# A change to a kernel

A Trainium2 kernel in raw Bass. Each change is traced through the code before it is run; then its result is given, and at the end why.

## The inputs

From the reference program:

~~~python
kernel_name = 'mk_gnn_preln_d2_gnn_r64_08cb88'
~~~

The reference program's inputs, by name, type and shape:

~~~text
x: float32 [10000, 512]
src: int32 [2500]
dst: int32 [2500]
edge_attr_20: float32 [2500, 20]
edge_attr_3: float32 [2500, 3]
edge_weight: float32 [2500]
L0_gnn_W_in2f_s: float32 [128, 128]
L0_gnn_W_in2f_v: float32 [128, 128]
L0_gnn_Wf1: float32 [20, 128]
L0_gnn_bf1: float32 [128]
L0_gnn_Wf2: float32 [128, 768]
L0_gnn_bf2: float32 [768]
L0_gnn_W1_s: float32 [256, 128]
L0_gnn_W1_v: float32 [256, 128]
L0_gnn_W2_s: float32 [128, 128]
L0_gnn_W2_v: float32 [128, 128]
L1_gnn_Wq: float32 [512, 512]
L1_gnn_bq: float32 [512]
L1_gnn_Wkv: float32 [1024, 512]
L1_gnn_bkv: float32 [1024]
L1_gnn_Wo: float32 [512, 512]
L1_gnn_bo: float32 [512]
~~~

## The kernel

This version passes the check below. Parts that the changes do not touch are left out, as marked.

~~~python
import math
import numpy as np
import concourse.bass as bass
from concourse import mybir
from contextlib import ExitStack
P = 128
N = 10000
E = 2500
D = 512
C = 128
H = 8
DH = D // H
NRBF = 20
NT = 20
EP = NT * P
G = P - 1
ROWS = EP + 1
KW = G * NT + 1
NHI = N // P + 1
Q = 4
NONE = N
NOROW = 30000
OFF = 20000
PEEL = 4
PEEL_A = 6
CH = 1024
FLAT = N * D // P
NCH = -(-FLAT // CH)
FIRST = 12
REST = NCH - FIRST - NT
EPS = 1e-5
Y0 = 1.0 / math.sqrt(4.0 * math.pi)
Y1 = math.sqrt(3.0 / (4.0 * math.pi))
BIG = 3.0e38
H_SCALE = 2.0 ** 11
W_TOP = 2.0 ** 14
EXPONENT = 0x7F800000
ONE_OVER = 254 << 23
def wait(eng, sem, n):
    if isinstance(n, int) and n <= 0:
        return
    eng.wait_ge(sem, n)
def dma_count(t, b):
    return 8 * (t - b) + 16
def apart(eng, made, *values):
    for v in values:
        if not isinstance(v, int):
            eng.lower_val(v)
    eng.wait_ge(made, 8)
def real(t):
    return not isinstance(t, int) or 0 <= t < NT
def chunk_width(c):
    return FLAT - c * CH if isinstance(c, int) and c == NCH - 1 else CH
def over_tiles(eng, lag, step, peel=PEEL):
    for tau in range(peel):
        step(tau, tau % 2)
    with eng.Fori(0, (NT - peel) // 2) as k:
        step(2 * k + peel, 0)
        step(2 * k + peel + 1, 1)
    for tau in range(NT, NT + lag):
        step(tau, tau % 2)
def gnn_kernel(nc, x, src_cols, edge_cols, f_t, rcut_cols, r_cols,
# ... lines 63 to 69 left out
    MID = EP // 2
    ALU = mybir.AluOpType
    ACT = mybir.ActivationFunctionType
    AX = mybir.AxisListType
    RC, RF = 1.0 / math.sqrt(C), 1.0 / math.sqrt(2 * C)
    SC_A = Y0 * RC * RF
    SC_B = Y1 / math.sqrt(3.0) * RC * RF
    SC_C = Y1 * RC * RF * RC
    SC_D = Y0 * RC * RF * RC
    SC_S2 = RC
    SCALE = 1.0 / math.sqrt(DH)
# ... lines 81 to 83 left out
    with ctx:
        def sb(name, shape, dt=f32):
            return ctx.enter_context(nc.sbuf_tensor(name, shape, dt))
        def pb(name, shape, dt=f32):
            return ctx.enter_context(nc.psum_tensor(name, shape, dt))
        def sem(name):
            return ctx.enter_context(nc.semaphore(name))
        def pair(name, shape, dt=f32):
            return [sb(f"{name}{b}", shape, dt) for b in range(2)]
        def sems(name):
            return [sem(f"{name}{b}") for b in range(2)]
        WT = sb("WT", [P, 4, EP])
        XO = sb("XO", [P, NT, D])
# ... lines 97 to 101 left out
        WA = sb("WA", [P, 4, 4, D])
# ... lines 103 to 117 left out
        vw_f = sb("vw_f", [P, EP // 2])
        rank_s, rank_d = sb("rank_s", [P, NT], i32), sb("rank_d", [P, NT], i32)
        sk_row = sb("sk_row", [P, EP])
        sk_f = sk_row[:, 0:KW + 1]
        dk_f = key_row[:, 0:KW + 1]
        ko_i, kn_i = sb("ko_i", [P, NT, 2], i32), sb("kn_i", [P, NT, 2], i32)
        sk_c, dk_c = sb("sk_c", [P, NT]), sb("dk_c", [P, NT])
        kn_f = sb("kn_f", [P, NT])
        cont = sb("cont", [P, NT])
        srow_i, drow_i = sb("srow_i", [P, NT], i32), sb("drow_i", [P, NT], i32)
        sx_i, dx_i, ds_i = sb("sx_i", [P, NT], i32), sb("dx_i", [P, NT], i32), sb("ds_i", [P, NT], i32)
        slot_i = sb("slot_i", [P, NT], i32)
        mask = pair("mask", [P, P])
        dist, lane = mask
        ident, upto, before = sb("ident", [P, P]), sb("upto", [P, P]), sb("before", [P, P])
        ident_b = sb("ident_b", [P, P], bf16)
        eps = sb("eps", [P, 1])
        half = sb("half", [P, 1])
        zero_row = sb("zero_row", [1, D])
        none_i = sb("none_i", [1, 2], i32)
        norow_i = XO[:, 5, 0:80].bitcast(i32)
        rcut = sb("rcut", [P, NT])
        r_sb, r_sq, u, ur = (sb(n, [P, NT, 3]) for n in ("r_sb", "r_sq", "u", "ur"))
        rn2, rn = sb("rn2", [P, NT]), sb("rn", [P, NT])
        st, mv = pair("st", [P, 12]), pair("mv", [P, 4])
        std, rstd, nb = pair("std", [P, 2]), pair("rstd", [P, 2]), pair("nb", [P, 2])
        h = pair("h", [P, D])
        hd = pair("hd", [P, C])
        hT = pair("hT", [P, 5 * C])
        M = pair("M", [P, 6, C])
        Pt = pair("Pt", [P, D])
        Dr = pair("Dr", [P, 3 * C])
        xg = pair("xg", [P, D])
        base = pair("base", [P, CH + 2 * H])
        qk, hs_o = sb("qk", [P, 2, D]), sb("hs_o", [P, 4, D])
        sz, se, sp = ([Dr[b][:, k * C:(k + 1) * C] for b in range(2)] for k in range(3))
        hTd, hTs = ([r.bitcast(f16).rearrange("p (part e) -> p part e", part=2) for r in rs] for rs in (
            [M[b][:, 0:4, :].rearrange("p k c -> p (k c)") for b in range(2)],
            [hT[b][:, 0:D] for b in range(2)]))
        hs = [hs_o[:, b, :] for b in range(2)]
        late = WT[:, :, :].rearrange("p k e -> p (k e)")[:, 4 * EP - 4 * D:]
        xd, xb = ([late[:, (2 * k + b) * D:(2 * k + b + 1) * D] for b in range(2)] for k in range(2))
        qs, ks = [qk[:, 0, :]] * 2, [qk[:, 1, :]] * 2
        td0, td1, ts0, ts1 = (sb(n, [P, 1], i32) for n in ("td0", "td1", "ts0", "ts1"))
        a_sb = pair("a_sb", [P, H])
        aT, mT, eT = pair("aT", [H, P]), pair("mT", [H, P]), pair("eT", [H, P])
        same = sk_f[0:H, :]
        same_back = before[0:H, :]
        ex = pair("ex", [P, H])
        va = [base[b][:, D:2 * D + H] for b in range(2)]
        vw = [vw_f[:, b * (D + H):(b + 1) * (D + H)] for b in range(2)]
        rden = pair("rden", [P, H])
        o_sb = [hs_o[:, 2 + b, :] for b in range(2)]
        oT = [base[b][:, 0:D] for b in range(2)]
        y = Pt
        banks = [pb(f"bank{i}", [P, 512]) for i in range(8)]
        uses = {"xa": 1, "pa": 1, "ra": 1, "ea": 2, "xb": 1, "xc": 1, "sc": 1, "oc": 1}
        idx_all = sb("idx_all", [P, 2 * sum(uses.values())], i32)
        idx, at = {}, 0
        for n, k in uses.items():
            idx[n] = [idx_all[:, at + b * k:at + (b + 1) * k] for b in range(2)]
            at += 2 * k
        w_parts = WT[:, :, :].rearrange("p k e -> p (k e)")[:, 0:12 * D].bitcast(f16)\
            .rearrange("p (w part k d) -> p w part k d", w=3, part=2, k=4)
        norm2, norm = sb("norm2", [P, 3]), sb("norm", [P, 3])
        pow2, inv2 = sb("pow2", [P, 3], i32), sb("inv2", [P, 3], i32)
        w_scale, descale = sb("w_scale", [P, 3]), sb("descale", [P, 3])
        squares = hs_o[:, :, :].rearrange("p k d -> p (k d)")
        ones = hs_o[:, 0, 0:P]
        free = WA[:, 0:3].rearrange("p w k d -> p (w k d)")
        class Sort:
            def __init__(s, name, keys, rank, hi_hot, lo_hot, hi_rows, earlier, sums, bank, same_keys, looked_up):
                s.keys, s.rank, s.hi_hot, s.lo_hot = keys, rank, hi_hot, lo_hot
                s.hi_rows, s.earlier = hi_rows.bitcast(f16)[:, 0:EP], earlier.bitcast(f16)[:, 0:EP]
                s.hi, s.lo = sb(name + "_hi", [P, NT], i32), sb(name + "_lo", [P, NT], i32)
                s.total, s.run = sums[0:NHI, 0, :], sums[0:NHI, 1, :]
                s.first = sums[0:NHI, 2, 0:P // 2].bitcast(f16)
                s.sum, s.start = sb(name + "_sum", [NHI, 1]), sb(name + "_start", [NHI, 1])
                s.count = sb(name + "_count", [P, NT])
                s.sums_bank, s.rows_bank = banks[bank], banks[bank + 1]
                s.same_keys, s.looked_up = same_keys, looked_up
                (s.v_hot, s.p_turn, s.s_turn, s.p_hist, s.s_hist, s.v_first,
                 s.p_same, s.v_same, s.p_rank, s.v_prod, s.v_rank) = (
                    sem(name + "_" + n) for n in ("v_hot p_turn s_turn p_hist s_hist "
                                                  "v_first p_same v_same p_rank v_prod v_rank").split())
        spare = XO[:, 5:10, :].rearrange("p a d -> p (a d)")[:, 80:].bitcast(bf16)
        by_src = Sort("src", key_col_i[:, :], rank_s,
                      spare[:, EP:EP + NT * NHI].rearrange("p (t c) -> p t c", t=NT),
                      spare[:, 0:EP].rearrange("p (t c) -> p t c", t=NT),
                      free[0:NHI, 0:EP], key_row[0:NHI, :], M[0],
                      0, [hT[b][:, 0:Q * P // 2].bitcast(bf16) for b in range(2)], h)
        by_dst = Sort("dst", edge_i[:, :, 0], rank_d,
                      free[:, 2 * EP:2 * EP + NT * NHI // 2].bitcast(bf16).rearrange("p (t c) -> p t c", t=NT),
                      vw_f[:, :].bitcast(bf16).rearrange("p (t c) -> p t c", t=NT),
                      free[0:NHI, EP:2 * EP], sk_row[0:NHI, :], M[1],
                      2, [Dr[b][:, 0:Q * P // 2].bitcast(bf16) for b in range(2)], Pt)
        sorts = (by_src, by_dst)
        ident_h = free[0:NHI, 12 * D - P // 2:12 * D].bitcast(f16)[:, 0:NHI]
        g_idx = {n: sem("g_idx_" + n) for n in uses}
        d_cols = sem("d_cols")
        d_wf, d_wl0, d_wl1 = sem("d_wf"), sem("d_wl0"), sem("d_wl1")
        d_init, d_bias = sem("d_init"), sem("d_bias")
        g_const = sem("g_const")
        v_const = sem("v_const")
        v_keys = sem("v_keys")
        v_unit, s_unit = sem("v_unit"), sem("s_unit")
        p_wv = sem("p_wv")
        p_pre, v_hid, s_soft, p_filt, s_filt = (
            sem(n) for n in ("p_pre", "v_hid", "s_soft", "p_filt", "s_filt"))
        base_in, base_out, v_base, g_base = sems("base_in"), sems("base_out"), sem("v_base"), sem("g_base")
        a_x = sems("a_x")
        av_mom, as_std, av_nb, as_h, av_hd, ap_T, as_hT, ap_X, av_M, ap_O, as_D, as_S, av_P = (
            sem(n) for n in ("av_mom", "as_std", "av_nb", "as_h", "av_hd", "ap_T",
                             "as_hT", "ap_X", "av_M", "ap_O", "as_D", "as_S", "av_P"))
        av_hdp = sem("av_hdp")
        a_scat = sems("a_scat")
        g_skey = sem("g_skey")
        d_sk, bv_sk = sem("d_sk"), sem("bv_sk")
        b_x, b_P = sems("b_x"), sems("b_P")
        bv_mask, bv_carry, bp_cum, bp_st, bv_neg, bv_pos, bs_exp, bs_ln, bv_sp, bp_s2, bv_x1, bv_s1, bv_xo = (
            sem(n) for n in ("bv_mask", "bv_carry", "bp_cum", "bp_st", "bv_neg", "bv_pos", "bs_exp", "bs_ln",
                             "bv_sp", "bp_s2", "bv_x1", "bv_s1", "bv_xo"))
        v_sorted = sem("v_sorted")
        b_x1c = sems("b_x1c")
        a_drec, g_table = sems("a_drec"), sem("g_table")
        g_ones = sem("g_ones")
        p_norm, s_norm, v_scale, s_w = (sem(n) for n in ("p_norm", "s_norm", "v_scale", "s_w"))
        d_dk, cg_src = sem("d_dk"), sem("cg_src")
        c_x, c_td, c_ts, c_xd, c_xs, c_out = (sems(n) for n in ("c_x", "c_td", "c_ts", "c_xd", "c_xs", "c_out"))
        (cv_stats, cv_mom, cs_std, cv_nb, cs_hd, cs_hs, cp_Td, cs_hTd, cv_hTd, cp_Ts, cs_hTs, cv_hTs,
         cp_q, cp_k, cp_v, cv_q, cv_k, cv_a, cp_aT, cs_aT, cv_fwd, cv_e, cp_E, cs_ex, cv_mask,
         cv_v, cv_carry, cv_vw, cp_cum, cv_den, cv_o, cp_oT, cs_oT, cp_y, cv_y, cg_y) = (
            sem("c_" + n) for n in (
                "stats mom std nb hd hs Td hTd_hi hTd_lo Ts hTs_hi hTs_lo q k v qs ks a aTp aTs fwd e E ex mask "
                "vs carry vw cum den o oTp oTs yp yv yg").split())
        def add_bias(eng, c, b, added):
            width = chunk_width(c)
            if not isinstance(c, int):
                apart(eng, g_const, dma_count(c, b))
            wait(eng, base_in[b], dma_count(c, b))
            k, w = max(width // D, 1), min(width, D)
            v = base[b][:, 0:width].rearrange("p (k d) -> p k d", k=k)
            eng.tensor_tensor(v, v, bo_rot[:, 0:w].unsqueeze(1).broadcast_to([P, k, w]), ALU.add)\
               .then_inc(added, 1)
        def high_rows(eng, s):
            for r in range(-(-NT // 8)):
                eng.wait_ge(s.p_turn, r + 1)
                w = min(8, NT - 8 * r) * P
                out, turned = s.hi_rows[:, 8 * P * r:8 * P * r + w], s.rows_bank[:, :].bitcast(bf16)[0:NHI, 0:w]
                if s is by_src:
                    eng.activation(out, turned, ACT.Copy).then_inc(s.s_turn, 1)
                else:
                    eng.tensor_copy(out, turned).then_inc(s.s_turn, 1)
        block = ctx.enter_context(nc.Block())
        @block.sync
        def _(sp_):
            eng = sp_
            eng.dma_start(edge_i[:, :, :], edge_cols).then_inc(d_cols, 16)
            eng.dma_start(key_col_i[:, :], src_cols).then_inc(d_cols, 16)
            eng.dma_start(f_sb, f_t).then_inc(d_wf, 16)
            eng.dma_start(wf1_sb[:, :], wf1).then_inc(d_wf, 16)
            eng.dma_start(bf1_sb[:, :], bf1).then_inc(d_wf, 16)
            eng.dma_start(wf2_sb[:, :, :], wf2).then_inc(d_wf, 16)
            eng.dma_start(bf2_sb[:, :], bf2).then_inc(d_wf, 16)
            eng.dma_start(rcut[:, :], rcut_cols).then_inc(d_wl0, 16)
            eng.dma_start(r_sb[:, :, :], r_cols).then_inc(d_wl0, 16)
            for dst, src in ((w_s_sb, w_s), (w_v_sb, w_v), (w1v_t_sb, w1v_t[0]), (w1vt_b_sb, w1v_t[1]),
                             (w2s_sb, w2s), (w2v_sb, w2v)):
                eng.dma_start(dst[:, :], src).then_inc(d_wl0, 16)
            eng.dma_start(w1s_sb[:, :, :], w1s).then_inc(d_wl0, 16)
            eng.dma_start(bo_rot[:, :], bass.AP(bo2.tensor, 0, [[0, P // 8], [D // 8, 8], [1, D]]))\
               .then_inc(d_bias, 16)
            eng.wait_ge(g_const, 8)
            eng.dma_start(psort[0:1, :], zero_row[:, :]).then_inc(d_init, 16)
            eng.dma_start(skey[0:1, :], none_i[:, 0:1]).then_inc(d_init, 16)
            eng.dma_start(drec[0:1, :], none_i[:, :]).then_inc(d_init, 16)
            eng.dma_start(table.rearrange("(p f) one -> p (f one)", p=P), norow_i).then_inc(d_init, 16)
            for dst, src in ((bq_sb, bq), (bk_sb, bk), (bv_sb, bv), (bo_sb, bo2[:, 0:D])):
                eng.dma_start(dst[:, :], src.partition_broadcast(P)).then_inc(d_bias, 16)
            def sorted_columns(rows, w, s):
                with nc.allow_non_contiguous_dma(reason="columns of keys"):
                    for k, dst in enumerate((ko_i, kn_i)):
                        eng.dma_start(dst[:, :, 0:w], bass.AP(rows.tensor, w * k, [[w, P], [w * G, NT], [1, w]]))\
                           .then_inc(s, 16)
            def base_load(c, b):
                w = chunk_width(c)
                wait(eng, base_out[b], dma_count(c - 2, b))
                eng.dma_start(base[b][:, 0:w], x_flat[:, bass.ds(c * CH, w)]).then_inc(base_in[b], 16)
            def base_store(c, b, added, n):
                w = chunk_width(c)
                wait(eng, added, n)
                eng.dma_start(out_flat[:, bass.ds(c * CH, w)], base[b][:, 0:w]).then_inc(base_out[b], 16)
            base_load(0, 0)
            base_load(1, 1)
            base_store(0, 0, g_base, 1)
            with eng.Fori(0, (FIRST - 2) // 2) as k:
                for b in range(2):
                    base_load(2 * k + 2 + b, b)
                    base_store(2 * k + 1 + b, 1 - b, g_base, 2 * k + 2 + b)
            def step_a(tau, b):
                if real(tau):
                    base_load(FIRST + tau, b)
                if isinstance(tau, int) and tau == 0:
                    base_store(FIRST - 1, 1, g_base, FIRST)
                elif real(tau - 1):
                    base_store(FIRST + tau - 1, 1 - b, v_base, tau)
                if isinstance(tau, int) and tau in (2, 4, 6):
                    eng.wait_ge(by_src.v_rank, NT // Q + 1)
                    eng.wait_ge(by_dst.v_rank, NT // Q + 1)
                    dst, src = ((wq_sb, wq), (wk_sb, wk), (wv_sb, wv))[tau // 2 - 1]
                    eng.dma_start(dst, src).then_inc(d_wl1, 16)
                if isinstance(tau, int) and tau == PEEL_A + 5:
                    eng.wait_ge(g_skey, 16 * NT)
                    eng.wait_ge(v_hid, EP // D + 2)
                    eng.wait_ge(p_filt, 4 * EP // D)
                    sorted_columns(skey, 1, d_sk)
                    eng.dma_start(src_keys, bass.AP(skey.tensor, 0, [[0, P], [1, KW + 1]])).then_inc(d_sk, 16)
            over_tiles(eng, 2, step_a, PEEL_A + 6)
            for b in range(2):
                eng.wait_ge(a_scat[b], 8 * NT)
            def step_b(tau, b):
                if real(tau):
                    wait(eng, bp_st, tau - 1)
                    eng.dma_start(Pt[b][:, :], psort[bass.ds(G * tau, P), :]).then_inc(b_P[b], 16)
                if isinstance(tau, int) and tau == 1:
                    eng.wait_ge(v_sorted, 1)
                    for q in range(2):
                        eng.wait_ge(a_drec[q], 8 * NT)
                    sorted_columns(drec, 2, d_dk)
                    eng.dma_start(records,
                                  bass.AP(drec.tensor, 0, [[0, P], [1, 2 * (KW + 1)]])).then_inc(d_dk, 16)
                    eng.wait_ge(d_wl1, 48)
                    eng.dma_start(wo_sb, wo).then_inc(d_wl1, 16)
                if isinstance(tau, int) and 0 <= tau - 2 < REST:
                    base_load(FIRST + NT + tau - 2, b)
                if isinstance(tau, int) and 0 <= tau - 3 < REST:
                    base_store(FIRST + NT + tau - 3, 1 - b, v_base, NT + tau - 2)
                if real(tau - 4):
                    t = tau - 4
                    if not isinstance(tau, int):
                        apart(eng, g_const, t + 1, t - 1)
                    wait(eng, bv_s1, t + 1)
                    wait(eng, bv_xo, t - 1)
                    eng.dma_start(x1c[bass.ds(P * t, P), :], XO[:, t, :]).then_inc(b_x1c[b], 16)
            over_tiles(eng, 4, step_b, REST + 4)
            for b in range(2):
                eng.wait_ge(base_out[b], 8 * NCH)
                eng.wait_ge(b_x1c[b], 8 * NT)
                eng.wait_ge(c_out[b], 8 * NT)
        @block.gpsimd
        def _(eng):
            eng.iota(dist[:, :], [[1, P]], base=0, channel_multiplier=-1,
                     allow_small_or_imprecise_dtypes=True).then_inc(g_const, 1)
            eng.memset(zero_row[:, :], 0.0).then_inc(g_const, 1)
            eng.memset(none_i[:, :], NONE).then_inc(g_const, 1)
            eng.memset(eps[:, :], EPS).then_inc(g_const, 1)
            eng.memset(half[:, :], 0.5).then_inc(g_const, 1)
            eng.memset(norow_i, NOROW).then_inc(g_const, 1)
            eng.iota(slot_i[:, :], [[P, NT]], base=0, channel_multiplier=1).then_inc(g_const, 1)
            eng.iota(lane[:, :], [[1, P]], base=0, channel_multiplier=0,
                     allow_small_or_imprecise_dtypes=True).then_inc(g_const, 1)
            def wait_apart(eng, s, n):
                if not isinstance(n, int):
                    apart(eng, g_const, n)
                wait(eng, s, n)
            def gather(dst, src, idx, rows, s):
                eng.indirect_dma_start(out=dst, out_offset=None, in_=src,
                                       in_offset=bass.IndirectOffsetOnAxis(ap=idx, axis=0),
                                       bounds_check=rows - 1, oob_is_err=False).then_inc(s, 16)
            def scatter(dst, idx, src, rows, s):
                eng.indirect_dma_start(out=dst, out_offset=bass.IndirectOffsetOnAxis(ap=idx, axis=0),
                                       in_=src, in_offset=None,
                                       bounds_check=rows - 1, oob_is_err=False).then_inc(s, 16)
            def pick(name, t, b, column, users):
                s = g_idx[name]
                for u_ in users:
                    wait_apart(eng, u_[b], dma_count(t - 2, b))
                eng.tensor_copy(idx[name][b][:, :], column[:, t] if len(column.shape) == 3
                                else column[:, bass.ds(t, 1)]).then_inc(s, 1)
                wait_apart(eng, s, t + 1)
                return idx[name][b][:, :]
            eng.wait_ge(v_keys, 1)
            for tau in range(2):
                gather(xg[tau][:, :], x, pick("xa", tau, tau, xidx, []), N, a_x[tau])
            eng.wait_ge(d_init, 64)
            eng.wait_ge(d_bias, 80)
            with eng.Fori(0, FIRST // 2) as k:
                for b in range(2):
                    add_bias(eng, 2 * k + b, b, g_base)
            for s in sorts:
                eng.wait_ge(s.v_rank, NT // Q + 1)
            def spread(tau, steps):
                if not isinstance(tau, int) or not 0 <= tau < steps:
                    return ()
                return range(NT * tau // steps, NT * (tau + 1) // steps)
            def step_a(tau, b):
                if real(tau) and not (isinstance(tau, int) and tau < 2):
                    wait_apart(eng, as_h, tau - 1)
                    gather(xg[b][:, :], x, pick("xa", tau, b, xidx, [a_x]), N, a_x[b])
                if real(tau - 5):
                    t = tau - 5
                    wait_apart(eng, av_P, t + 1)
                    wait_apart(eng, as_S, t + 1)
                    scatter(psort, pick("pa", t, 1 - b, rank_s, [a_scat]), Pt[1 - b][:, :], ROWS, a_scat[1 - b])
                if real(tau - 2):
                    scatter(drec, pick("ra", tau - 2, b, rank_d, [a_drec]),
                            pick("ea", tau - 2, b, edge_i, [a_drec]), ROWS, a_drec[b])
                for t in spread(tau - 2, PEEL_A + 2):
                    scatter(skey, rank_s[:, t:t + 1], key_col_i[:, t:t + 1], ROWS, g_skey)
            over_tiles(eng, 5, step_a, PEEL_A + 4)
            eng.wait_ge(d_bias, 80)
            eng.wait_ge(v_sorted, 1)
            def step_b(tau, b):
                if real(tau):
                    wait_apart(eng, bv_x1, tau - 1)
                    gather(xg[b][:, :], x, pick("xb", tau, b, sx_i, [b_x]), N, b_x[b])
                for t in spread(tau, REST + 2):
                    scatter(table, srow_i[:, t:t + 1], slot_i[:, t:t + 1], N, g_table)
            over_tiles(eng, 2, step_b, REST + 2)
            eng.wait_ge(v_sorted, 2)
            eng.wait_ge(g_table, 16 * NT)
            td, ts = (td0, td1), (ts0, ts1)
            def lookups(t, b):
                dst_rows = pick("xc", t, b, dx_i, [c_x, c_td])
                gather(xd[b][:, :], x, dst_rows, N, c_x[b])
                gather(td[b][:, :], table, dst_rows, N, c_td[b])
                gather(ts[b][:, :], table, pick("sc", t, b, ds_i, [c_ts]), N, c_ts[b])
            def updated(t, b):
                wait_apart(eng, c_x[b], dma_count(t, b))
                wait_apart(eng, c_td[b], dma_count(t, b))
                gather(xd[b][:, :], x1c, td[b][:, :], EP, c_xd[b])
                wait_apart(eng, c_ts[b], dma_count(t, b))
                gather(xg[b][:, :], x1c, ts[b][:, :], EP, c_xs[b])
            def step_c(tau, b):
                if real(tau - 1):
                    if isinstance(tau, int) and tau == 1:
                        for q in range(2):
                            eng.wait_ge(b_x1c[q], 8 * NT)
                    updated(tau - 1, 1 - b)
                if real(tau - 2):
                    t = tau - 2
                    wait_apart(eng, cv_y, t - 1)
                    wait_apart(eng, c_xd[b], dma_count(t, b))
                    eng.tensor_tensor(xb[b][:, :], xd[b][:, :], bo_sb[:, :], ALU.add).then_inc(cg_y, 1)
                if real(tau):
                    wait_apart(eng, cs_hs, tau - 1)
                    wait_apart(eng, cg_y, tau - 1)
                    lookups(tau, b)
                if isinstance(tau, int) and tau == 0:
                    for q in range(2):
                        eng.wait_ge(base_out[q], 8 * NCH)
                        eng.memset(va[q][:, D:D + H], 1.0).then_inc(g_ones, 1)
                if real(tau - 4):
                    t = tau - 4
                    wait_apart(eng, cv_y, t + 1)
                    scatter(out, pick("oc", t, b, drow_i, [c_out]), y[b][:, :], N, c_out[b])
                if isinstance(tau, int) and 1 <= tau < PEEL:
                    if tau == 1:
                        eng.wait_ge(bv_xo, NT)
                    for t in range(NT):
                        if t % (PEEL - 1) == tau - 1:
                            scatter(out, srow_i[:, t:t + 1], XO[:, t, :], N, cg_src)
                    if tau == PEEL - 1:
                        eng.wait_ge(cg_src, 16 * NT)
            over_tiles(eng, 4, step_c)
            for b in range(2):
                eng.wait_ge(c_out[b], 8 * NT)
        @block.scalar
        def _(eng):
            eng.wait_ge(g_const, 8)
            def earlier(s, g):
                eng.wait_ge(s.p_hist, g + 1)
                w = Q if g < NT // Q - 1 else Q - 1
                last = eng.activation(s.earlier[:, (Q * g + 1) * P:(Q * g + 1 + w) * P],
                                      s.sums_bank[0:NHI, 0:w * P], ACT.Copy)
                if w < Q:
                    last = eng.activation(s.total, s.sums_bank[0:NHI, w * P:Q * P], ACT.Copy)
                last.then_inc(s.s_hist, 1)
            high_rows(eng, by_src)
            eng.wait_ge(v_hid, EP // D + 1)
            eng.activation(fe[:, :], fe[:, :], ACT.Exp).then_inc(s_soft, 1)
            eng.wait_ge(s_soft, 1)
            eng.activation(fe[:, :], fe[:, :], ACT.Ln, bias=half[:, :], scale=0.5).then_inc(s_soft, 1)
            for g in range(NT // Q):
                for s in sorts:
                    earlier(s, g)
            for c in range(EP // D):
                for k in range(4):
                    eng.wait_ge(p_filt, 4 * c + k + 1)
                    eng.activation(WT[:, k, c * D:(c + 1) * D], banks[4 + k][:, :], ACT.Identity,
                                   bias=bf2_sb[:, k:k + 1]).then_inc(s_filt, 1)
            eng.wait_ge(v_unit, 1)
            eng.activation(rn[:, :], rn2[:, :], ACT.Sqrt).then_inc(s_unit, 1)
            def step_a(tau, b):
                if isinstance(tau, int) and 0 <= tau - NT < 3:
                    i, w = tau - NT, (wq_sb, wk_sb, wv_sb)[tau - NT]
                    eng.wait_ge(d_wl1, 48)
                    wait(eng, s_norm, i)
                    eng.activation(squares, w.rearrange("p k d -> p (k d)"), ACT.Square,
                                   accum_out=norm2[:, i:i + 1]).then_inc(s_norm, 1)
                if real(tau):
                    wait(eng, av_mom, 2 * (tau + 1))
                    eng.activation(std[b][:, 0:1], mv[b][:, 1:2], ACT.Sqrt, bias=eps[:, :]).then_inc(as_std, 1)
                    wait(eng, av_nb, 2 * (tau + 1))
                    wait(eng, ap_T, tau - 1)
                    eng.activation(h[b][:, :], xg[b][:, :], ACT.Relu, bias=nb[b][:, 0:1],
                                   scale=rstd[b][:, 0:1]).then_inc(as_h, 1)
                if real(tau - 1):
                    t, q = tau - 1, 1 - b
                    wait(eng, ap_T, t + 1)
                    wait(eng, ap_X, t - 1)
                    eng.activation(hT[q][:, 0:C], banks[1][:, 0:C], ACT.Copy)
                    eng.activation(hT[q][:, C:5 * C], banks[0][:, :], ACT.Copy).then_inc(as_hT, 1)
                if real(tau - 3):
                    t, q = tau - 3, 1 - b
                    apart(eng, g_const, t + 1, t - 1)
                    wait(eng, ap_O, t + 1)
                    wait(eng, av_P, t - 1)
                    eng.activation(Dr[q][:, :], banks[4][:, 0:3 * C], ACT.Copy,
                                   scale=rcut[:, bass.ds(t, 1)]).then_inc(as_D, 1)
                    apart(eng, g_const, dma_count(t - 2, q))
                    wait(eng, a_scat[q], dma_count(t - 2, q))
                    eng.activation(Pt[q][:, 0:C], banks[4][:, 3 * C:4 * C], ACT.Copy,
                                   scale=rcut[:, bass.ds(t, 1)]).then_inc(as_S, 1)
            over_tiles(eng, 3, step_a, PEEL_A)
            eng.wait_ge(p_norm, 1)
            eng.activation(norm[:, :], banks[7][:, 0:3], ACT.Sqrt).then_inc(s_norm, 1)
            eng.wait_ge(av_M, NT)
            eng.wait_ge(v_scale, 5)
            for i, w in enumerate((wq_sb, wk_sb, wv_sb)):
                eng.activation(w_parts[:, i, 0], w, ACT.Copy, scale=w_scale[:, i:i + 1]).then_inc(s_w, 1)
            def step_b(tau, b):
                if real(tau - 1):
                    t, q = tau - 1, 1 - b
                    wait(eng, bv_neg, t + 1)
                    eng.activation(se[q][:, :], se[q][:, :], ACT.Exp).then_inc(bs_exp, 1)
                    wait(eng, bs_exp, t + 1)
                    eng.activation(se[q][:, :], se[q][:, :], ACT.Ln, bias=half[:, :], scale=0.5)\
                       .then_inc(bs_ln, 1)
            over_tiles(eng, 2, step_b)
            def step_c(tau, b):
                if real(tau - 2):
                    wait(eng, cp_E, tau - 1)
                    eng.activation(ex[b][:, :], banks[5][:, P:P + H], ACT.Exp).then_inc(cs_ex, 1)
                if real(tau):
# ... lines 563 to 583 left out
                if real(tau - 1):
                    t, q = tau - 1, 1 - b
                    wait(eng, cp_aT, t + 1)
                    wait(eng, cv_e, t - 1)
                    first = 0 if isinstance(t, int) and t == 0 else 1
                    eng.activation(aT[q][:, first:P], banks[5][0:H, first:P], ACT.Copy, scale=SCALE)\
                       .then_inc(cs_aT, 1)
            over_tiles(eng, 2, step_c)
        @block.tensor
        def _(eng):
# ... lines 594 to 599 left out
            def turn(s):
                eng.wait_ge(s.v_hot, 2)
                for r in range(-(-NT // 8)):
                    wait(eng, s.s_turn, r)
                    for t in range(8 * r, min(8 * r + 8, NT)):
                        last = eng.transpose(s.rows_bank[:, :].bitcast(bf16)[0:NHI, (t % 8) * P:(t % 8 + 1) * P],
                                             s.hi_hot[:, t, :], ident_b[:, :])
                    last.then_inc(s.p_turn, 1)
            def histogram(s, g):
                eng.wait_ge(s.v_hot, 3)
                wait(eng, s.s_hist, g)
                for j in range(Q):
                    o = s.sums_bank[0:NHI, j * P:(j + 1) * P]
                    for t in range(Q * g, Q * g + j + 1):
                        last = eng.matmul(o, s.hi_hot[:, t, :], s.lo_hot[:, t, :],
                                          start=(t == Q * g), stop=False)
                    last = eng.matmul(o, ident_h, s.earlier[:, Q * g * P:(Q * g + 1) * P], start=False, stop=True)
                last.then_inc(s.p_hist, 1)
            def starts(s):
                eng.wait_ge(s.v_first, 2)
                eng.wait_ge(v_const, 7)
                eng.matmul(s.sums_bank[0:NHI, P:P + 1], upto[0:NHI, 0:NHI], s.sum[:, :], start=True, stop=True)\
                   .then_inc(s.p_hist, 1)
            def same_high(s, r):
                wait(eng, s.v_same, r)
                eng.wait_ge(s.s_turn, -(-NT // 8))
                for t in range(Q * r, Q * r + Q):
                    rows = s.hi_rows[:, t * P:(t + 1) * P]
                    last = eng.matmul(s.rows_bank[:, (t % Q) * P:(t % Q + 1) * P], rows, rows, start=True, stop=True)
                last.then_inc(s.p_same, 1)
# ... lines 630 to 669 left out
            def step_a(tau, b):
                if real(tau - 2):
                    t = tau - 2
                    wait(eng, as_hT, t + 1)
                    wait(eng, av_M, t)
                    eng.matmul(banks[3][:, 0:C], w_s_sb[:, :], hT[b][:, 0:C], start=True, stop=True)
                    eng.matmul(banks[2][:, :], w_v_sb[:, :], hT[b][:, C:5 * C], start=True, stop=True)\
                       .then_inc(ap_X, 1)
                if real(tau - 1):
                    t, q = tau - 1, 1 - b
                    wait(eng, as_h, t + 1)
                    wait(eng, as_hT, t)
                    eng.transpose(banks[1][:, 0:C], h[q][:, 0:C], ident[:, :])
                    hv = h[q][:, C:4 * C].rearrange("p (c i) -> p i c", i=3)
                    for i in range(3):
                        eng.transpose(banks[0][:, i * C:(i + 1) * C], hv[:, i, :], ident[:, :])
                    wait(eng, av_hd, t + 1)
                    eng.transpose(banks[0][:, 3 * C:4 * C], hd[q][:, :], ident[:, :]).then_inc(ap_T, 1)
                if real(tau - 3):
                    t, q = tau - 3, 1 - b
                    wait(eng, av_M, t + 1)
                    wait(eng, as_S, t)
                    wait(eng, av_P, t)
                    for i in range(3):
                        eng.matmul(banks[4][:, i * C:(i + 1) * C], M[q][:, 3 + i, :], wvb[:, :],
                                   start=True, stop=True)
                    eng.matmul(banks[4][:, 3 * C:4 * C], M[q][:, 0, :], w1s_sb[:, 0, :], start=True, stop=False)
                    eng.matmul(banks[4][:, 3 * C:4 * C], M[q][:, 1, :], w1s_sb[:, 1, :], start=False, stop=True)
                    eng.matmul(banks[5][:, 0:C], M[q][:, 2, :], wva[:, :], start=True, stop=True)\
                       .then_inc(ap_O, 1)
            over_tiles(eng, 3, step_a, PEEL_A)
            eng.wait_ge(s_norm, 3)
            eng.wait_ge(v_scale, 1)
            eng.matmul(banks[7][:, 0:3], ones, norm2[:, :], start=True, stop=True).then_inc(p_norm, 1)
            def step_b(tau, b):
                if real(tau - 1):
                    t, q = tau - 1, 1 - b
# ... lines 707 to 714 left out
                if real(tau - 3):
# ... lines 716 to 718 left out
                    eng.matmul(banks[3][:, 0:C], sp[q][:, :], w2s_sb[:, :], start=True, stop=True).then_inc(bp_s2, 1)
            over_tiles(eng, 3, step_b, PEEL_A)
            eng.wait_ge(d_wl1, 64)
            eng.wait_ge(s_w, 3)
            eng.wait_ge(v_scale, 8)
            def project(bank, h_parts, w, s):
                parts = ((0, 0), (0, 1), (1, 0))
                for k in range(4):
                    for i, (a, c) in enumerate(parts):
                        last = eng.matmul(bank[:, :], h_parts[:, a, k * C:(k + 1) * C], w_parts[:, w, c, k, :],
                                          start=(k == 0 and i == 0), stop=(k == 3 and i == 2))
                last.then_inc(s, 1)
            def step_c(tau, b):
# ... lines 732 to 780 left out
                if real(tau - 2):
                    wait(eng, cs_oT, t2 + 1)
                    if not isinstance(t2, int) or t2 < NT - 1:
                        wait(eng, cv_carry, t2 + 2)
                    for k in range(4):
                        last = eng.matmul(banks[7][:, :], oT[b][:, k * C:(k + 1) * C], wo_sb[:, k, :],
                                          start=(k == 0), stop=(k == 3))
                    last.then_inc(cp_y, 1)
            over_tiles(eng, 2, step_c)
        @block.vector
        def _(eng):
            def by_tile(row):
                return row[:, :].rearrange("p (t e) -> p t e", t=NT)
            def link(ins, s, n):
                ins.then_inc(s, 1)
                wait(eng, s, n)
# ... lines 797 to 825 left out
            def same_before(s, r):
                eng.wait_ge(s.p_same, r + 1)
                wait(eng, s.p_rank, r - 1)
                eng.tensor_tensor(s.same_keys[r % 2].rearrange("p (t e) -> p t e", t=Q),
                                  s.rows_bank[:, :].rearrange("p (t e) -> p t e", t=Q),
                                  before[:, :].unsqueeze(1).broadcast_to([P, Q, P]), ALU.mult).then_inc(s.v_same, 1)
            def take_ranks(s, r):
                eng.wait_ge(s.p_rank, r + 1)
                p = s.looked_up[r % 2][:, :].rearrange("p (t e) -> p t e", t=Q)
                wait(eng, s.v_rank, r - 1)
                eng.tensor_tensor(p, s.sums_bank[:, :].rearrange("p (t e) -> p t e", t=Q),
                                  s.lo_hot[:, Q * r:Q * r + Q, :], ALU.mult).then_inc(s.v_prod, 1)
                eng.wait_ge(s.v_prod, r + 1)
                eng.tensor_reduce(s.count[:, Q * r:Q * r + Q], p, AX.X, ALU.add).then_inc(s.v_rank, 1)
# ... lines 840 to 879 left out
            def step_a(tau, b):
                if real(tau):
                    wait(eng, a_x[b], dma_count(tau, b))
                    eng.bn_stats(st[b][:, 0:6], xg[b][:, :]).then_inc(av_mom, 1)
                    apart(eng, g_const, 2 * tau + 1)
                    wait(eng, av_mom, 2 * tau + 1)
                    eng.bn_aggr(mv[b][:, 0:2], st[b][:, 0:6]).then_inc(av_mom, 1)
                if real(tau - 1):
                    t, q = tau - 1, 1 - b
                    wait(eng, as_h, t + 1)
                    wait(eng, ap_T, t - 1)
                    hv = h[q][:, C:4 * C].rearrange("p (c i) -> p i c", i=3)
                    eng.tensor_scalar(hd[q][:, :], hv[:, 0, :], u[:, t, 0:1], None, ALU.mult).then_inc(av_hdp, 1)
                    wait(eng, av_hdp, 2 * t + 1)
                    eng.scalar_tensor_tensor(hd[q][:, :], hv[:, 1, :], u[:, t, 1:2], hd[q][:, :],
                                             ALU.mult, ALU.add).then_inc(av_hdp, 1)
                    wait(eng, av_hdp, 2 * t + 2)
                    eng.scalar_tensor_tensor(hd[q][:, :], hv[:, 2, :], u[:, t, 2:3], hd[q][:, :],
                                             ALU.mult, ALU.add).then_inc(av_hd, 1)
                if real(tau - 4):
                    t = tau - 4
                    wait(eng, as_D, t + 1)
                    wait(eng, a_scat[b], dma_count(t - 2, b))
                    pv = Pt[b][:, C:4 * C].rearrange("p (c i) -> p i c", i=3)
                    for i in range(3):
                        last = eng.scalar_tensor_tensor(pv[:, i, :], banks[5][:, 0:C], ur[:, t, i:i + 1],
                                                        Dr[b][:, i * C:(i + 1) * C], ALU.mult, ALU.add)
                    last.then_inc(av_P, 1)
                if real(tau):
                    wait(eng, as_std, tau + 1)
                    eng.reciprocal(rstd[b][:, 0:1], std[b][:, 0:1]).then_inc(av_nb, 1)
                    wait(eng, av_nb, 2 * tau + 1)
                    eng.scalar_tensor_tensor(nb[b][:, 0:1], mv[b][:, 0:1], -1.0, rstd[b][:, 0:1],
                                             ALU.mult, ALU.mult).then_inc(av_nb, 1)
                if real(tau - 2):
                    t = tau - 2
                    wait(eng, ap_X, t + 1)
                    wait(eng, ap_O, t - 1)
                    w = [WT[:, k, bass.ds(P * t, P)] for k in range(4)]
                    stt = eng.scalar_tensor_tensor
                    stt(M[b][:, 0, :], banks[3][:, 0:C], SC_A, w[0], ALU.mult, ALU.mult)
                    stt(M[b][:, 2, :], banks[3][:, 0:C], SC_C, w[2], ALU.mult, ALU.mult)
                    stt(M[b][:, 1, :], banks[2][:, 3 * C:4 * C], SC_B, w[1], ALU.mult, ALU.mult)
                    stt(M[b][:, 3:6, :], banks[2][:, 0:3 * C].rearrange("p (i c) -> p i c", i=3), SC_D,
                        w[3].unsqueeze(1).broadcast_to([P, 3, C]), ALU.mult, ALU.mult).then_inc(av_M, 1)
                if real(tau):
                    add_bias(eng, FIRST + tau, b, v_base)
            over_tiles(eng, 4, step_a, PEEL_A)
            eng.wait_ge(d_sk, 48)
            eng.tensor_copy(sk_f[:, :], src_keys)
# ... lines 930 to 933 left out
            def last_rows(key_c, rows_i, s, n):
                eng.tensor_tensor(cont[:, :], key_c[:, :], kn_f[:, :], ALU.is_equal).then_inc(s, 1)
                eng.wait_ge(s, n)
                eng.scalar_tensor_tensor(cont[:, :], cont[:, :], float(OFF), key_c[:, :], ALU.mult, ALU.add)\
                   .then_inc(s, 1)
                eng.wait_ge(s, n + 1)
                eng.memset(cont[0:1, :], float(OFF)).then_inc(s, 1)
                eng.wait_ge(s, n + 2)
                eng.tensor_copy(rows_i[:, :], cont[:, :]).then_inc(s, 1)
                eng.wait_ge(s, n + 3)
# ... lines 944 to 961 left out
            def masks(t, b, keys, col, s):
                eng.scalar_tensor_tensor(mask[b][:, 1:P], keys[:, bass.ds(G * t + 1, G)], col[:, bass.ds(t, 1)],
                                         upto[:, 1:P], ALU.is_equal, ALU.mult)
                eng.tensor_scalar(mask[b][:, 0:1], keys[:, bass.ds(G * t + G, 1)], col[:, bass.ds(t, 1)], None,
                                  ALU.is_equal).then_inc(s, 1)
            def dst_records():
                eng.wait_ge(d_dk, 48)
                rec = records.rearrange("p (e two) -> p e two", two=2)
                eng.tensor_copy(dk_f[:, :], rec[:, :, 0])
                eng.tensor_copy(kn_f[:, :], kn_i[:, :, 0])
                eng.tensor_scalar(dx_i[:, :], ko_i[:, :, 0], float(N - 1), None, ALU.min)
                eng.tensor_scalar(ds_i[:, :], ko_i[:, :, 1], float(N - 1), None, ALU.min)
                eng.tensor_copy(dk_c[:, :], ko_i[:, :, 0]).then_inc(bv_sk, 1)
                eng.wait_ge(bv_sk, 6)
                last_rows(dk_c, drow_i, bv_sk, 7)
                eng.nop().then_inc(v_sorted, 1)
            def step_b(tau, b):
                if isinstance(tau, int) and tau == PEEL - 1:
                    dst_records()
                if real(tau - 1) and (not isinstance(tau, int) or tau - 1 > 0):
                    t, q = tau - 1, 1 - b
                    wait(eng, b_P[q], dma_count(t, q))
# ... lines 984 to 1007 left out
                if real(tau - 4):
# ... lines 1009 to 1011 left out
                    eng.scalar_tensor_tensor(XO[:, t, 0:C], banks[3][:, 0:C], SC_S2, XO[:, t, 0:C],
                                             ALU.mult, ALU.add).then_inc(bv_s1, 1)
                if isinstance(tau, int) and 0 <= tau - 2 < REST:
                    add_bias(eng, FIRST + NT + tau - 2, b, v_base)
                if real(tau - 6):
                    t = tau - 6
                    wait(eng, b_x1c[b], dma_count(t, b))
                    eng.tensor_tensor(XO[:, t, :], XO[:, t, :], bo_sb[:, :], ALU.add).then_inc(bv_xo, 1)
            over_tiles(eng, 6, step_b, REST + 2)
            def step_c(tau, b):
                if real(tau - 2):
                    t = tau - 2
                    wait(eng, cs_aT, t + 1)
                    if not isinstance(t, int) or t > 0:
                        eng.tensor_copy(aT[b][:, 0:1], mT[1 - b][:, P - 1:P]).then_inc(cv_fwd, 1)
                    else:
# ... lines 1028 to 1066 left out
                if real(tau):
# ... lines 1068 to 1070 left out
                    eng.scalar_tensor_tensor(nb[b][:, :], mv[b][:, 0:4:2], -1.0, rstd[b][:, :],
                                             ALU.mult, ALU.mult).then_inc(cv_nb, 1)
                if isinstance(tau, int) and tau == 0:
                    eng.tensor_tensor(same[:, 1:KW + 1], dk_f[0:H, 1:KW + 1], dk_f[0:H, 0:KW], ALU.is_equal)
                    eng.memset(same[:, 0:1], 0.0).then_inc(bv_sk, 1)
# ... lines 1076 to 1110 left out
                if real(tau - 1):
                    wait(eng, cp_v, t + 1)
                    eng.scalar_tensor_tensor(va[q][:, 0:D], banks[3][:, :], descale[:, 2:3], bv_sb[:, :],
                                             ALU.mult, ALU.add).then_inc(cv_v, 1)
                    if not isinstance(t, int) or t > 0:
                        wait(eng, cv_v, t + 1)
                        eng.tensor_copy(va[q][0:1, 0:D], banks[4][0:1, :])
# ... lines 1118 to 1120 left out
                if real(tau):
                    wait(eng, cs_hTs, tau + 1)
                    eng.scalar_tensor_tensor(hTs[b][:, 1], banks[0][:, :], H_SCALE, hTs[b][:, 0],
                                             ALU.mult, ALU.subtract).then_inc(cv_hTs, 1)
            over_tiles(eng, 3, step_c, PEEL_A)
def _tiles(a, fill):
    rest = np.full((EP - E,) + a.shape[1:], fill, a.dtype)
    a = np.concatenate([a, rest]).reshape((NT, P) + a.shape[1:])
    return np.ascontiguousarray(np.swapaxes(a, 0, 1))
def _blocks(w):
    return np.ascontiguousarray(w.T.reshape(4, C, D).transpose(1, 0, 2))
def kernel(**inputs):
# ... lines 1133 to 1160 left out
    for name, v in order:
        v = np.ascontiguousarray(v)
        arrays[name + "_dram"] = v
        args[name] = nc.dram_tensor(name + "_dram", v.shape, mybir.dt.from_np(v.dtype), kind="ExternalInput").ap()
    f32, i32 = mybir.dt.float32, mybir.dt.int32
    args["out"] = nc.dram_tensor("out_dram", (N, D), f32, kind="ExternalOutput").ap()
    for name, shape, dt in (("psort", (ROWS, D), f32), ("skey", (ROWS, 1), i32), ("drec", (ROWS, 2), i32),
                            ("table", (P * 80, 1), i32), ("x1c", (EP, D), f32)):
        args[name] = nc.dram_tensor(name + "_scratch", shape, dt).ap()
# ... lines 1170 to 1173 left out
~~~

## The check

Each version is built for the chip and then run in the instruction-level simulator with its race detector on. The run must end, and the outputs must be finite and agree with the reference within bounds. A version can fail by a data race, a semaphore race, a deadlock, NaN or inf, wrong values, a read of memory that it has not written, or a refusal by the build. The simulator fills memory that was never written with NaN and refuses most reads of bytes that still belong to an earlier tile. The race detector takes semaphore waits and drains, with what follows from them, as order. Queue order serves between TensorE's matmuls and transposes, except in the row-tile case below; on another engine it does not order a compute instruction's write after an earlier compute instruction's read, whatever the distance. It also counts as data races, when nothing orders them, two engines on one PSUM bank and 32-partition quadrant, reads included; two matmuls from different row tiles of one tiling mode into one bank and quadrant; and two Pool instructions in which different Q7 cores both read or both write the same 16 partitions, the cores being counted from each operand's start partition. A wait on an engine's compute instruction covers its earlier compute instructions. Most reads of SBUF or PSUM bytes last written under another tensor's name are refused, padding included.

## Change 1, to the kernel above

~~~diff
--- before.py
+++ after.py
@@ -315,12 +315,12 @@
                     base_load(2 * k + 2 + b, b)
                     base_store(2 * k + 1 + b, 1 - b, g_base, 2 * k + 2 + b)
             def step_a(tau, b):
-                if real(tau):
-                    base_load(FIRST + tau, b)
                 if isinstance(tau, int) and tau == 0:
                     base_store(FIRST - 1, 1, g_base, FIRST)
                 elif real(tau - 1):
                     base_store(FIRST + tau - 1, 1 - b, v_base, tau)
+                if real(tau):
+                    base_load(FIRST + tau, b)
                 if isinstance(tau, int) and tau in (2, 4, 6):
                     eng.wait_ge(by_src.v_rank, NT // Q + 1)
                     eng.wait_ge(by_dst.v_rank, NT // Q + 1)
@@ -346,10 +346,9 @@
                     sorted_columns(drec, 2, d_dk)
                     eng.dma_start(records,
                                   bass.AP(drec.tensor, 0, [[0, P], [1, 2 * (KW + 1)]])).then_inc(d_dk, 16)
+                if isinstance(tau, int) and tau == NT:
                     eng.wait_ge(d_wl1, 48)
                     eng.dma_start(wo_sb, wo).then_inc(d_wl1, 16)
-                if isinstance(tau, int) and 0 <= tau - 2 < REST:
-                    base_load(FIRST + NT + tau - 2, b)
                 if isinstance(tau, int) and 0 <= tau - 3 < REST:
                     base_store(FIRST + NT + tau - 3, 1 - b, v_base, NT + tau - 2)
                 if real(tau - 4):
@@ -359,6 +358,8 @@
                     wait(eng, bv_s1, t + 1)
                     wait(eng, bv_xo, t - 1)
                     eng.dma_start(x1c[bass.ds(P * t, P), :], XO[:, t, :]).then_inc(b_x1c[b], 16)
+                if isinstance(tau, int) and 0 <= tau - 2 < REST:
+                    base_load(FIRST + NT + tau - 2, b)
             over_tiles(eng, 4, step_b, REST + 4)
             for b in range(2):
                 eng.wait_ge(base_out[b], 8 * NCH)
~~~

### Trace

1. Hunks, in order.
   - Sync `step_a`: `base_load(FIRST + tau, b)` moves below the `base_store` pair. It touches `base[b]`, `base_in`, `base_out`, `g_base` and `v_base`.
   - Sync `step_b`: the `d_wl1` wait and the `wo_sb` load move from `tau == 1` to `tau == NT`. The step's `base_load(FIRST + NT + tau - 2, b)` is taken out of its old place.
   - Sync `step_b`: the same load is put after the `x1c` store, so it now follows `wait(eng, bv_s1, t + 1)` and `wait(eng, bv_xo, t - 1)`.

2. Constants: FLAT = 10000*512/128 = 40000, NCH = 40, REST = 40 - 12 - 20 = 8. Sync `step_b` peels 12 steps, its loop covers 12 to 19, and 20 to 23 run as plain ints. So `tau == NT` is reached once and `wo` is still loaded.

3. Hunk 1: can store-before-load close a circle with Vector?
   - tau = 0: `base_store(11, 1, g_base, 12)` waits for the twelve GpSimd adds. Chunk 11 was loaded in the earlier loop (k = 4, b = 1), and GpSimd's adds need only `v_keys`, `d_init`, `d_bias` and those loads. Then chunk 12 waits `base_out[0]` >= dma_count(10, 0) = 96, and chunk 10 was stored at k = 4, b = 1.
   - tau = 1: the store of chunk 12 waits `v_base` >= 1, which Vector's step 0 gives from the load of chunk 12, issued at sync step 0.
   - tau = 13: the store of chunk 24 waits 13, given by Vector step 12; the load of 25 follows, and Vector step 13 is its user.
   - tau = 20: the store of chunk 31 waits 20; no load follows.
   Each wait points one Vector step back, so the circle does not form. Buffer reuse is still held by `base_out`.

4. Hunk 2: does a printed line need `wo` earlier? TensorE's `eng.wait_ge(d_wl1, 64)` comes after its `step_b`. Scalar's waits are for 48. Before `tau == NT` sync needs `bv_s1` and `bv_xo` counts from Vector `step_b`, none from TensorE `step_c`. The wait for 48 still stands in front of the fourth increment, so Scalar's 48 has a single meaning, and TensorE's 64 is the total of the four loads. The definition of `wo_sb` is left out; the earlier version kept it resident from step 1, so later arrival takes no bytes from another holder. This place is sound by the printed lines.

5. Hunk 3: Vector `step_b` order per step, as printed, is `bv_s1` for t = tau - 4, then `add_bias(eng, FIRST + NT + tau - 2, b, v_base)`, then under `real(tau - 6)` the `XO` add with `.then_inc(bv_xo, 1)`. Is the `bv_s1` half of the new dependence harmless? At sync step tau, `bv_s1` >= tau - 3 is needed; Vector produces it in step tau ahead of `add_bias`. tau = 4: count 1, given before `add_bias` of chunk 34. That half is satisfied.

6. Now the `bv_xo` half: sync step tau waits t - 1 = tau - 5.
   - tau = 4 and 5: values -1 and 0, and `wait` returns without a wait.
   - tau = 6, b = 0, t = 2: `wait(eng, bv_xo, 1)`. The first increment is the item t = 0, in Vector step 6 (`real(tau - 6)`).
   - In Vector step 6, before that increment, stands `add_bias` of chunk 12 + 20 + 4 = 36, guarded by 0 <= 4 < 8. It waits `base_in[0]` >= dma_count(36, 0) = 8*36 + 16 = 304.
   - Chunks 0, 2, ..., 34 on buffer 0 are 18 loads, giving 288. The increment to 304 comes from `base_load(36, 0)`.
   - That load is now after `wait(eng, bv_xo, 1)` in sync step 6. Sync waits for Vector's `bv_xo`, and Vector waits for sync's load.

7. Could another source break the circle? GpSimd's `eng.wait_ge(bv_xo, NT)` asks for 20, which the one printed increment per tile supplies exactly, and no other printed line raises `bv_xo`. `base_in` is raised only in `base_load`, always on the sync queue. The store of chunk 35 at step 6 needs `v_base` 25 (20 + 4 + 1 = tau - 2 + 20 = 24 in the code), from Vector step 5, so sync does reach the wait.

8. Correction to step 7: the count is NT + tau - 2 = 24, from the adds of chunks 12 to 35, the last in Vector step 5. Sync does arrive at the blocking wait. Before the change the load of 36 preceded it, so Vector could proceed.

9. Some of Vector's `step_b` is left out, but the order of `add_bias` and `bv_xo` is printed. The Trainium skill's hang page names an unsatisfiable set of semaphore waits as a usual cause of hangs. Hunks 1 and 2 hold; hunk 3 stops both engines at step 6 on every schedule, ahead of any output comparison. Forecast: a deadlock.

Verdict before the run: it deadlocks (chance of passing: 2 in 100).

### Result

The version deadlocked.

~~~text
DeadlockException: Deadlock detected!
simulate(): machine quiescent with 10 timeline(s) still parked — deadlock:
  Core 0: SP waits for DVE, DVE waits for SP.
  The program has branches, so an instruction said to be still to come may never run.
  Core 0: SP is stuck at I-273 (DMACopy, kernel.py:360): bv_xo (Sem190) is 0 and must be >= 1. DVE I-3838 (TensorTensor, kernel.py:1020) would add 1, but comes 1 instruction after I-3836, where DVE is stuck; 11 more instructions would add to it.
  Core 0: DVE is stuck at I-3836 (TensorTensor, kernel.py:260): base_in0 (Sem147) is 288 and must be >= 304. SP I-275 (DMACopy, kernel.py:305) would add 16, but comes 1 instruction after I-273, where SP is stuck; 1 more instruction would add to it.
  Core 0: ACT is stuck at I-1704 (Activation, kernel.py:554): bv_neg (Sem182) is 5 and must be >= 6. DVE I-3853 (TensorScalarPtr, kernel.py:1002) would add 1, but comes 11 instructions after I-3836, where DVE is stuck; 6 more instructions would add to it.
  Core 0: PL is stuck at I-971 (EventSemaphore, just before kernel.py:396): bv_x1 (Sem188) is 5 and must be >= 6. DVE I-3848 (TensorTensor, kernel.py:997) would add 1, but c
~~~

## Trying a fix

Step 6 found this fault: SP's `bv_xo` 0 of 1 is its wait for t = 2, and DVE's `base_in0` 288 of 304 is chunk 36. Its load must precede the `bv_xo` wait; placing it after `base_store` keeps the change's store-first order.

~~~diff
--- before.py
+++ after.py
@@ -352,4 +352,6 @@
                 if isinstance(tau, int) and 0 <= tau - 3 < REST:
                     base_store(FIRST + NT + tau - 3, 1 - b, v_base, NT + tau - 2)
+                if isinstance(tau, int) and 0 <= tau - 2 < REST:
+                    base_load(FIRST + NT + tau - 2, b)
                 if real(tau - 4):
                     t = tau - 4
@@ -359,6 +361,4 @@
                     wait(eng, bv_xo, t - 1)
                     eng.dma_start(x1c[bass.ds(P * t, P), :], XO[:, t, :]).then_inc(b_x1c[b], 16)
-                if isinstance(tau, int) and 0 <= tau - 2 < REST:
-                    base_load(FIRST + NT + tau - 2, b)
             over_tiles(eng, 4, step_b, REST + 4)
             for b in range(2):
~~~

At step 6 the store of chunk 35 needs `v_base` 24, from Vector step 5; the load of 36 then goes out before `bv_xo` is awaited. Chunks 32 to 39 follow the same pattern, with `base_out` still guarding reuse. The moved `wo_sb` load keeps its wait for 48, ahead of TensorE's 64. What remains is a left-out user of the space of `wo_sb` or a left-out wait, a small risk. Chance of passing: 92 in 100.

The patched version passed the check.

The pass confirms the cure: chunk 36's load is issued ahead of the `bv_xo` wait, and no printed place is left to mend. Given up is only the load's place below the `x1c` store; it still follows `base_store`, as the change set out. The `step_a` and `wo_sb` moves passed with it, though neither was run alone, and the patched version was not run on a chip.

## Why change 1 failed

The rule that decides it: each queue runs its waits in order, so two queues stop for good when each has its next wait in front of the increment that the other needs. It comes from the in-order waits of sync and Vector `step_b`. Before the change the load of chunk 36 stood ahead of the `x1c` store's waits. A chip would hang too: the Trainium skill's hang page lists unsatisfiable semaphore waits as a cause.

The trace in hindsight. The forecast was right, by the true cause, and step 6 decided it. Step 7 has one false number: "The store of chunk 35 at step 6 needs `v_base` 25"; the right value is 24, as step 8 corrects. Step 3 says that GpSimd's adds "need only `v_keys`, `d_init`, `d_bias` and those loads"; `add_bias` inside the loop also waits for `g_const`, which GpSimd itself raises before, so the conclusion stands. Step 4 could not see the left-out definition of `wo_sb`; its claim that "later arrival takes no bytes from another holder" leans on the earlier version, which loaded `wo` there from step 1 and passed. The patched version keeps the `tau == NT` load and the reordered sync `step_a`, and passes, which agrees with steps 3 and 4 in the simulator.

To carry over. When an instruction that raises a semaphore, such as a load, is moved below a wait on the same queue, find what gives that wait's increment and check whether it stands, directly or through other queues, behind a wait that needs the moved instruction's increment.
